# A change to a kernel

A Trainium2 kernel in Tile for eight cores. Each change is traced through the code before it is run; then its result is given, and at the end why.

## The inputs

From the reference program:

~~~python
kernel_name = 'mk_macaron_d2_jaxref_r8_6e575e'
~~~

The reference program's inputs, by name, type and shape, before any split over the cores:

~~~text
L0_attn_x: bfloat16 [1, 2048, 128]
L0_attn_Wq: bfloat16 [256, 128]
L0_attn_Wkv_down: bfloat16 [64, 128]
L0_attn_Wk_up: bfloat16 [256, 64]
L0_attn_Wv_up: bfloat16 [256, 64]
L0_attn_Wo: bfloat16 [128, 256]
L0_ffn_Wr: bfloat16 [128, 8]
L0_ffn_br: bfloat16 [8]
L0_ffn_W1: bfloat16 [8, 128, 512]
L0_ffn_b1: bfloat16 [8, 512]
L0_ffn_W2: bfloat16 [8, 512, 256]
L0_ffn_b2: bfloat16 [8, 256]
L0_ffn_W3: bfloat16 [8, 256, 128]
L0_ffn_b3: bfloat16 [8, 128]
L1_attn_Wqkv: bfloat16 [128, 384]
L1_attn_Wo: bfloat16 [128, 128]
L1_ffn_router_w: bfloat16 [32, 128]
L1_ffn_router_bias: bfloat16 [32]
L1_ffn_gate_w: bfloat16 [32, 128, 128]
L1_ffn_up_w: bfloat16 [32, 128, 128]
L1_ffn_down_w: bfloat16 [32, 128, 128]
L1_ffn_sgate_w: bfloat16 [512, 128]
L1_ffn_sup_w: bfloat16 [512, 128]
L1_ffn_sdown_w: bfloat16 [128, 512]
~~~

## The kernel

This version passes the check below.

~~~python
import numpy as np
import concourse.bass as bass
from concourse import mybir
BF = mybir.dt.bfloat16
F32 = mybir.dt.float32
FH = mybir.dt.float16
U32 = mybir.dt.uint32
ACT = mybir.ActivationFunctionType
ALU = mybir.AluOpType
AX = mybir.AxisListType
EV = (1, 3, 5, 7)
GROUPS = [list(range(8))]
SHIFT0 = 40.0
SC0 = 32 ** -0.5
SC1 = 8 ** -0.5
LMIN, LMAX = 1e-30, 1e25
def input_shard_spec():
    m = ("core_a", "core_b", "hbm")
    return {
        "L0_attn_x": (None, m, None),
        "L1_ffn_gate_w": (m, None, None),
        "L1_ffn_up_w": (m, None, None),
        "L1_ffn_down_w": (m, None, None),
    }
def _consts():
    c = np.zeros((128, 152), np.float32)
    c[:, :128] = np.eye(128)
    c[np.arange(128), 128 + np.arange(128) // 8] = 1.0
    c[:, 144:152] = np.arange(8)
    return c
def _rope():
    inv = 1.0 / 10000.0 ** (np.arange(0, 8, 2, dtype=np.float32) / 8)
    fr = np.outer(np.arange(2048, dtype=np.float32), inv).astype(np.float32)
    emb = np.concatenate([fr, fr], -1)
    cos, sin = np.cos(emb), np.sin(emb)
    out = np.zeros((8, 128, 2, 2, 128), np.float32)
    for r in range(8):
        for a in range(2):
            tok = r * 256 + 2 * np.arange(128) + a
            for p in range(128):
                out[r, p, a, 0] = cos[tok, p % 8]
                out[r, p, a, 1] = sin[tok, p % 8]
    return out.reshape(8 * 128, 512)
class K:
    def __init__(self, tc, ins, outs, pools):
        self.tc, self.nc, self.ins, self.out = tc, tc.nc, ins, outs[0]
        self.safe = self.warm = False
        self.pend = []
        self.wp, self.sp, self.pt, self.pp, self.dp = pools
    def sc(self):
        return self.pp.tile([128, 512], F32, tag="sc", name="sc", bufs=3)
    def acc(self):
        return self.pp.tile([128, 512], F32, tag="acc", name="acc", bufs=2)
    def warmup(self, inst, n):
        if not self.warm:
            return
        with self.tc.high_priority(offset=-3000):
            for _ in range(n):
                j = self.nc.tensor.matmul(self.pj[:], lhsT=self.junk[:, 0:128], rhs=self.junk[:], start=True, stop=True)
                self.tc.add_manual_dep(j.ins, inst.ins.name,
                                       mybir.DependencyInfo(mybir.DependencyClass.Sync, mybir.DependencyReason.DATA), reason="warm")
    def warmtile(self):
        self.pj = self.acc()
        self.warm = True
        yield 0.1
    def good(self, rl, off, n):
        if self.safe:
            return
        nc = self.nc
        c = self.sp.tile([128, 16], F32, tag="gc", name="gc")
        nc.gpsimd.tensor_scalar(c[:, 0:n], rl, LMIN, LMAX, op0=ALU.max, op1=ALU.min)
        nc.vector.tensor_tensor(self.flag[:, off:off + n], c[:, 0:n], rl, ALU.is_equal)
    def ballot(self):
        self.exchange(self.flags[:], self.flag[:])
        yield 0.1
    def verdict(self):
        nc = self.nc
        ps = self.pp.tile([128, 512], F32, tag="sc", name="pf", bufs=3)
        nc.tensor.matmul(ps[0:1, 0:384], lhsT=self.idone[:], rhs=self.flags[:].rearrange("p r c -> p (r c)"), start=True, stop=True)
        n = self.sp.tile([1, 1], F32, tag="nbad", name="nbad")
        nc.vector.tensor_reduce(n[:], ps[0:1, 0:384], AX.X, ALU.add)
        self.bad = self.const([1, 1], mybir.dt.int32, "bad")
        nc.vector.tensor_scalar(self.bad[:], n[:], float(384 * 128), None, op0=ALU.not_equal)
        yield 0.1
    def misc(self, shape=(128, 512), dt=F32):
        return self.pp.tile(list(shape), dt, tag="misc", name="misc", bufs=3)
    def scm(self, shape=(128, 512), dt=F32):
        return self.pp.tile(list(shape), dt, tag="sc", name="scm", bufs=3)
    def const(self, shape, dt, name):
        return self.wp.tile(shape, dt, name=name, tag=name)
    def after(self, inst, anchor):
        self.tc.add_manual_dep(inst.ins, anchor.ins.name,
                               mybir.DependencyInfo(mybir.DependencyClass.NoSync, mybir.DependencyReason.DATA), reason="issue order")
        return inst
    def load(self):
        nc, ins = self.nc, self.ins
        pid = nc.gpsimd.partition_id()
        self.x = self.const([128, 2, 128], F32, "x")
        xb = self.sp.tile([128, 2, 128], BF, tag="xnf0", name="xb", bufs=1)
        nc.sync.dma_start(out=xb[:], in_=ins["L0_attn_x"][0].rearrange("(p a) d -> p a d", a=2))
        cst = self.const([128, 152], F32, "cst")
        nc.scalar.dma_start(out=cst[:], in_=nc.inline_tensor(_consts(), name="cst_tab")[:, :])
        self.cst = cst
        self.idf = cst[:, 0:128]
        self.iota8 = cst[:, 144:152]
        self.bp = self.const([128, 896], BF, "bp")
        nc.vector.memset(self.bp[:], 0.0)
        self.mpad = [self.const([128, 128], FH, f"mpad{a}") for a in range(2)]
        for a in range(2):
            nc.vector.memset(self.mpad[a][:], 0.0)
        self.mhalf = self.const([128, 1], F32, "mhalf")
        nc.gpsimd.memset(self.mhalf[:], -0.5)
        self.wr = self.const([128, 8], BF, "wr")
        nc.sync.dma_start(out=self.wr[:], in_=ins["L0_ffn_Wr"][:, :])
        self.br = self.const([128, 8], BF, "br")
        nc.sync.dma_start(out=self.br[:], in_=ins["L0_ffn_br"][:].partition_broadcast(128))
        nc.scalar.dma_start(out=self.bp[0:8, 0:512], in_=ins["L0_ffn_b1"][:, :])
        nc.scalar.dma_start(out=self.bp[0:8, 512:768], in_=ins["L0_ffn_b2"][:, :])
        nc.scalar.dma_start(out=self.bp[0:8, 768:896], in_=ins["L0_ffn_b3"][:, :])
        self.w1 = self.const([128, 8, 512], BF, "w1")
        self.w2 = self.const([128, 8, 4, 256], BF, "w2")
        self.w3 = self.const([128, 8, 2, 128], BF, "w3")
        w1 = ins["L0_ffn_W1"].rearrange("e d f -> d e f")
        w2 = ins["L0_ffn_W2"].rearrange("e (p c) g -> p e c g", c=4)
        w3 = ins["L0_ffn_W3"].rearrange("e (p c) d -> p e c d", c=2)
        for i in range(2):
            nc.sync.dma_start(out=self.w1[:, 4 * i:4 * i + 4], in_=w1[:, 4 * i:4 * i + 4])
        def ld(q, shape, src, name):
            t = self.const(shape, BF, name)
            q.dma_start(out=t[:], in_=src)
            return t
        self.kvd = ld(nc.scalar, [64, 128], ins["L0_attn_Wkv_down"][:, :], "kvd")
        self.wq = ld(nc.scalar, [32, 8, 128], ins["L0_attn_Wq"].rearrange("(h i) d -> i h d", i=32), "wq")
        self.wku = ld(nc.scalar, [32, 8, 64], ins["L0_attn_Wk_up"].rearrange("(h i) d -> i h d", i=32), "wku")
        for i in range(4):
            nc.sync.dma_start(out=self.w2[:, 2 * i:2 * i + 2], in_=w2[:, 2 * i:2 * i + 2])
        nc.sync.dma_start(out=self.w3[:], in_=w3)
        self.raw = {}
        self.raw["g"] = ld(nc.sync, [128, 4, 128], ins["L1_ffn_gate_w"].rearrange("e h d -> h e d"), "rawg")
        self.raw["u"] = ld(nc.sync, [128, 4, 128], ins["L1_ffn_up_w"].rearrange("e h d -> h e d"), "rawu")
        self.raw["d"] = ld(nc.sync, [128, 4, 128], ins["L1_ffn_down_w"].rearrange("e d h -> d e h"), "rawd")
        self.wvu = ld(nc.sync, [32, 8, 64], ins["L0_attn_Wv_up"].rearrange("(h i) d -> i h d", i=32), "wvu")
        self.wo0 = ld(nc.sync, [128, 256], ins["L0_attn_Wo"][:, :], "wo0")
        self.rw = ld(nc.sync, [32, 128], ins["L1_ffn_router_w"][:, :], "rw")
        self.rb = ld(nc.sync, [128, 32], ins["L1_ffn_router_bias"][:].partition_broadcast(128), "rb")
        self.sraw = {}
        self.sraw["g"] = ld(nc.sync, [128, 4, 128], ins["L1_ffn_sgate_w"].rearrange("(s h) d -> h s d", s=4), "srawg")
        self.sraw["u"] = ld(nc.sync, [128, 4, 128], ins["L1_ffn_sup_w"].rearrange("(s h) d -> h s d", s=4), "srawu")
        self.sraw["d"] = ld(nc.sync, [128, 4, 128], ins["L1_ffn_sdown_w"].rearrange("d (s h) -> d s h", s=4), "srawd")
        self.wqkv = ld(nc.sync, [128, 384], ins["L1_attn_Wqkv"][:, :], "wqkv")
        self.wo1 = ld(nc.sync, [128, 128], ins["L1_attn_Wo"][:, :], "wo1")
        self.rope = self.const([128, 2, 2, 128], F32, "rope")
        self.pid = pid
        nc.vector.tensor_copy(self.x[:], xb[:])
        self.idb = self.const([128, 128], BF, "idb")
        nc.vector.tensor_copy(self.idb[:], self.idf)
        self.idh = self.const([128, 128], FH, "idh")
        nc.vector.tensor_copy(self.idh[:], self.idf)
        self.wr32 = self.const([128, 8], F32, "wr32")
        nc.vector.tensor_copy(self.wr32[:], self.wr[:])
        self.mine0 = [self.const([128, 194], FH, f"mine0{a}") for a in range(2)]
        self.mine1 = [self.const([128, 272], FH, f"mine1{a}") for a in range(2)]
        self.qp = [self.const([128, 8, 128], FH, f"qp{a}") for a in range(2)]
        self.lat = [self.const([128, 8, 194], FH, f"lat{a}") for a in range(2)]
        self.kv1 = [self.const([128, 8, 272], FH, f"kv1{a}") for a in range(2)]
        self.flag = self.const([128, 48], FH, "flag")
        self.flags = self.const([128, 8, 48], FH, "flags")
        self.idone = self.const([128, 1], FH, "idone")
        nc.gpsimd.memset(self.idone[:], 1.0)
        self.mineo = [self.const([128, 128], BF, f"mineo{a}") for a in range(2)]
        self.ev = self.const([128, 8, 2, 128], BF, "ev")
    def init1(self):
        nc = self.nc
        for a in range(2):
            for i in (nc.gpsimd.memset(self.mine0[a][64:128, 0:128], 1.0),
                      nc.gpsimd.memset(self.mine0[a][:, 192:194], 1.0),
                      nc.gpsimd.memset(self.qp[a][64:128], -SHIFT0 / 64)):
                self.after(i, self.lastpow)
    def init2(self):
        nc = self.nc
        tab = nc.inline_tensor(_rope(), name="rope_tab")
        p = self.lastpow
        self.after(nc.gpsimd.dma_start(out=self.rope[:].rearrange("p a b c -> p (a b c)"), in_=tab[bass.ds(self.pid * 128, 128), :]), p)
        for a in range(2):
            self.after(nc.gpsimd.memset(self.mine1[a][:, 128:272], 1.0), p)
        self.m16 = self.const([128, 16, 128], FH, "m16")
        self.after(nc.gpsimd.tensor_copy(self.m16[:], self.cst[:, 128:144].unsqueeze(2).to_broadcast([128, 16, 128])), p)
    def prep0(self):
        nc = self.nc
        self.kvdT = self.const([128, 64], BF, "kvdT")
        ps = self.misc((128, 1024), BF)
        nc.tensor.transpose(ps[:, 0:64], self.kvd[:], self.idb[0:64, 0:64])
        nc.vector.tensor_copy(self.kvdT[:], ps[:, 0:64])
        self.A2 = self.const([128, 8, 64], FH, "A2")
        pa = self.misc()
        for h in range(8):
            nc.tensor.matmul(pa[:, 64 * h:64 * h + 64], lhsT=self.wq[:, h, :], rhs=self.wku[:, h, :], start=True, stop=True)
        nc.vector.tensor_scalar_mul(self.A2[:], pa[:].rearrange("p (h c) -> p h c", h=8), SC0)
    def prep1(self):
        nc = self.nc
        po = self.misc((128, 1024), BF)
        for h in range(8):
            self.after(nc.tensor.transpose(po[0:32, 128 * h:128 * h + 128], self.wo0[:, 32 * h:32 * h + 32], self.idb[:]), self.anchor)
        yield 1.2
        woT = self.const([32, 8, 128], BF, "woT")
        nc.vector.tensor_copy(woT[:], po[0:32, :].rearrange("p (h d) -> p h d", h=8))
        self.B = self.const([128, 4, 128], FH, "B")
        for j in range(2):
            pb = self.misc()
            for c in range(4):
                h = 2 * c + j
                nc.tensor.matmul(pb[64 * j:64 * j + 64, 128 * c:128 * c + 128], lhsT=self.wvu[:, h, :], rhs=woT[:, h, :], start=True, stop=True)
            nc.vector.tensor_copy(self.B[64 * j:64 * j + 64].rearrange("p c d -> p (c d)"), pb[64 * j:64 * j + 64, :])
            yield 1
        self.wrot = self.const([128, 2, 16, 2, 4], BF, "wrot")
        wv = self.wqkv[:, 0:256].rearrange("p (s h b c) -> p (s h) b c", s=2, h=16, b=2)
        ro = self.wrot[:].rearrange("p s h b c -> p (s h) b c")
        self.after(nc.vector.tensor_scalar_mul(ro[:, :, 0, :], wv[:, :, 1, :], -1.0), self.anchord)
        self.after(nc.vector.tensor_copy(ro[:, :, 1, :], wv[:, :, 0, :]), self.anchord)
    def prep2(self):
        nc = self.nc
        ps = self.misc((128, 32), BF)
        self.after(nc.tensor.transpose(ps[:], self.rw[:], self.idb[0:32, 0:32]), self.anchor)
        self.rwT = self.const([128, 32], F32, "rwT")
        nc.vector.tensor_copy(self.rwT[:], ps[:])
        self.wT, self.wS = {}, {}
        own = {}
        for nm in ("g", "u", "d"):
            ps = self.misc((128, 4, 128), BF)
            for i in range(4):
                self.after(nc.tensor.transpose(ps[:, i, :], self.raw[nm][:, i, :], self.idb[:]), self.anchor)
            own[nm] = self.sp.tile([128, 4, 128], BF, tag="us1" if nm == "d" else "us0", name="own", bufs=2)
            nc.vector.tensor_copy(own[nm][:], ps[:])
            yield 0.8
        for nm in ("g", "u", "d"):
            self.wT[nm] = self.const([128, 32, 128], BF, "wT" + nm)
            self.exchange(self.wT[nm][:].rearrange("p (r e) t -> p r (e t)", r=8), own[nm][:].rearrange("p e t -> p (e t)"))
            yield 2
        for nm in ("g", "u", "d"):
            ps = self.misc((128, 4, 128), BF)
            for i in range(4):
                self.after(nc.tensor.transpose(ps[:, i, :], self.sraw[nm][:, i, :], self.idb[:]), self.anchor)
            self.wS[nm] = self.const([128, 4, 128], BF, "wS" + nm)
            nc.vector.tensor_copy(self.wS[nm][:], ps[:])
            yield 0.8
    def W(self, nm, k):
        return self.wT[nm][:, k, :] if k < 32 else self.wS[nm][:, k - 32, :]
    def ln(self, a, dt):
        nc = self.nc
        x = self.x[:, a, :]
        st = self.sp.tile([128, 6], F32, tag="st" + str(a), name="st", bufs=1)
        mv = self.sp.tile([128, 2], F32, tag="mv" + str(a), name="mv", bufs=1)
        self.warmup(nc.vector.bn_stats(st[:], x), 4)
        nc.vector.bn_aggr(mv[:], st[:])
        ve = self.sp.tile([128, 1], F32, tag="ve" + str(a), name="ve", bufs=1)
        nc.vector.tensor_scalar_add(ve[:], mv[:, 1:2], 1e-5)
        rs = self.sp.tile([128, 1], F32, tag="rs" + str(a), name="rs", bufs=1)
        self.lastpow = nc.gpsimd.tensor_tensor(rs[:], ve[:], self.mhalf[:], ALU.pow)
        xn = self.sp.tile([128, 128], dt, tag="xn" + ("f" if dt == F32 else "b") + str(a), name="xn", bufs=1)
        nc.vector.tensor_scalar(xn[:], x, mv[:, 0:1], rs[:], op0=ALU.subtract, op1=ALU.mult)
        return xn
    def ln_T(self, a, router, al):
        nc = self.nc
        xT = self.sp.tile([128, 128], FH, tag="xT" + str(a), name="xT", bufs=1)
        if router:
            xn = self.ln(a, F32)
            yield 2.0
            ps = al((128, 128))
            nc.tensor.transpose(ps[:], xn[:], self.idf)
            x32 = self.sp.tile([128, 128], F32, tag="x32" + str(a), name="x32", bufs=1)
            nc.vector.tensor_copy(x32[:], ps[:])
            nc.vector.tensor_copy(xT[:], x32[:])
            yield 0.7
            return xT, x32
        xn = self.ln(a, FH)
        yield 2.0
        ps = al((128, 128), FH)
        nc.tensor.transpose(ps[:], xn[:], self.idh[:])
        nc.vector.tensor_copy(xT[:], ps[:])
        yield 0.7
        return xT
    def f0(self, a, al):
        nc = self.nc
        xT, x32 = yield from self.ln_T(a, True, al)
        pl = al((128, 8))
        nc.tensor.matmul(pl[:], lhsT=x32[:], rhs=self.wr32[:], start=True, stop=True)
        lg = self.sp.tile([128, 8], F32, tag="lg" + str(a), name="lg", bufs=1)
        nc.vector.tensor_add(lg[:], pl[:], self.br[:])
        m8 = self.sp.tile([128, 8], F32, tag="m8" + str(a), name="m8", bufs=1)
        nc.vector.max(m8[:], lg[:])
        i8 = self.sp.tile([128, 8], U32, tag="i8" + str(a), name="i8", bufs=1)
        nc.vector.max_index(i8[:], m8[:], lg[:])
        f8 = self.sp.tile([128, 1], F32, tag="f8" + str(a), name="f8", bufs=1)
        nc.vector.tensor_copy(f8[:], i8[:, 0:1])
        mp = self.mpad[a]
        nc.vector.tensor_scalar(mp[:, 0:8], self.iota8, f8[:], None, op0=ALU.is_equal)
        yield 1.5
        pt = al((128, 128), FH)
        nc.tensor.transpose(pt[:], mp[:], self.idh[:])
        mT = self.sp.tile([128, 128], FH, tag="mT" + str(a), name="mT", bufs=1)
        nc.vector.tensor_copy(mT[:], pt[:])
        mb = self.sp.tile([128, 8, 128], FH, tag="mb" + str(a), name="mb", bufs=1)
        for q in range(2):
            pb = al((128, 4, 128))
            for e in range(4):
                nc.tensor.matmul(pb[:, e, :], lhsT=mp[:, 4 * q + e:4 * q + e + 1].to_broadcast([128, 128]), rhs=self.idh[:], start=True, stop=True)
            nc.scalar.activation(mb[:, 4 * q:4 * q + 4], pb[:], ACT.Copy)
        xm = self.sp.tile([128, 8, 128], FH, tag="xm" + str(a), name="xm", bufs=1)
        nc.vector.tensor_tensor(xm[:], xT[:].unsqueeze(1).to_broadcast([128, 8, 128]), mb[:], ALU.mult)
        yield 2
        p1 = al((128, 4, 128))
        w1 = self.w1[:].rearrange("p e (f c) -> p e c f", c=4)
        bp1 = self.bp[:, 0:512].rearrange("p (f c) -> p c f", c=4)
        for c in range(4):
            nc.tensor.matmul(p1[:, c, :], lhsT=bp1[:, c, :], rhs=mT[:], start=True, stop=False)
            for e in range(8):
                nc.tensor.matmul(p1[:, c, :], lhsT=w1[:, e, c, :], rhs=xm[:, e, :], start=False, stop=e == 7)
            yield 0.6
        h1 = self.sp.tile([128, 4, 128], FH, tag="h1" + str(a), name="h1", bufs=1)
        self.warmup(nc.scalar.activation(h1[:], p1[:], ACT.Gelu), 3)
        p2 = al((128, 2, 128))
        w2 = self.w2[:].rearrange("p e c (f k) -> p e c k f", k=2)
        bp2 = self.bp[:, 512:768].rearrange("p (f k) -> p k f", k=2)
        nc.tensor.matmul(p2[:, 0, :], lhsT=bp2[:, 0, :], rhs=mT[:], start=True, stop=False, skip_group_check=True)
        nc.tensor.matmul(p2[:, 1, :], lhsT=bp2[:, 1, :], rhs=mT[:], start=False, stop=False, skip_group_check=True)
        for q in range(4):
            h1m = self.sp.tile([128, 2, 4, 128], FH, tag="h1m" + str(a), name="h1m", bufs=2)
            nc.vector.tensor_tensor(h1m[:], h1[:].unsqueeze(1).to_broadcast([128, 2, 4, 128]),
                                    mb[:, 2 * q:2 * q + 2].unsqueeze(2).to_broadcast([128, 2, 4, 128]), ALU.mult)
            for ee in range(2):
                e = 2 * q + ee
                for k in range(2):
                    for c in range(4):
                        nc.tensor.matmul(p2[:, k, :], lhsT=w2[:, e, c, k, :], rhs=h1m[:, ee, c, :], start=False,
                                         stop=e == 7 and c == 3, skip_group_check=True)
            yield 1.2
        h2 = self.sp.tile([128, 2, 128], FH, tag="h2" + str(a), name="h2", bufs=1)
        self.warmup(nc.scalar.activation(h2[:], p2[:], ACT.Gelu), 3)
        h2m = self.sp.tile([128, 8, 2, 128], FH, tag="h2m" + str(a), name="h2m", bufs=1)
        nc.vector.tensor_tensor(h2m[:], h2[:].unsqueeze(1).to_broadcast([128, 8, 2, 128]),
                                mb[:].unsqueeze(2).to_broadcast([128, 8, 2, 128]), ALU.mult)
        yield 1.5
        py = al((128, 128))
        nc.tensor.matmul(py[:], lhsT=mT[:], rhs=self.bp[:, 768:896], start=True, stop=False)
        for e in range(8):
            for k in range(2):
                self.lastl3 = nc.tensor.matmul(py[:], lhsT=h2m[:, e, k, :], rhs=self.w3[:, e, k, :], start=False, stop=e == 7 and k == 1)
        self.lastres = nc.vector.scalar_tensor_tensor(self.x[:, a, :], py[:], 0.5, self.x[:, a, :], op0=ALU.mult, op1=ALU.add)
        yield 1.3
    def exchange(self, dst, src, pat="R p f -> S p R f"):
        with self.tc.collective(replica_groups=GROUPS, shared_outs=[dst], sems=1) as cc:
            (recv,) = cc.sems
            cc.remote_dma_broadcast_einops(dst, src, remote_sem=recv, repeat=pat)
            cc.wait_inc(recv, 16, acquire=[dst])
    def qkv0(self, a, al):
        nc = self.nc
        xT = yield from self.ln_T(a, False, al)
        ps = al((128, 192))
        nc.tensor.matmul(ps[0:64, 0:128], lhsT=self.kvdT[:], rhs=xT[:], start=True, stop=True)
        nc.tensor.matmul(ps[:, 128:192], lhsT=xT[:], rhs=self.kvdT[:], start=True, stop=True)
        m = self.mine0[a]
        nc.vector.tensor_copy(m[0:64, 0:128], ps[0:64, 0:128])
        nc.vector.tensor_copy(m[:, 128:192], ps[:, 128:192])
        self.exchange(self.lat[a][:], m[:])
        qp = self.qp[a]
        for j in range(2):
            pq = al((64, 512))
            for i in range(4):
                nc.tensor.matmul(pq[:, 128 * i:128 * i + 128], lhsT=self.A2[:, 4 * j + i, :], rhs=xT[:], start=True, stop=True)
            nc.scalar.activation(qp[0:64, 4 * j:4 * j + 4].rearrange("p h t -> p (h t)"), pq[:], ACT.Copy)
            yield 0.7
    def attn0(self, a, half=None):
        nc = self.nc
        qp = self.qp[a]
        if half != 1:
            self.ac[a] = [self.acc() for _ in range(2)]
        acc = self.ac[a]
        n0, n1 = (0, 32) if half is None else (16 * half, 16 * half + 16)
        def score(n):
            kh, r, j = n // 16, n // 2 % 8, n % 2
            sc = self.sc()
            nc.tensor.matmul(sc[:], lhsT=self.lat[kh][:, r, 0:128],
                             rhs=qp[:, 4 * j:4 * j + 4].rearrange("p h t -> p (h t)"), start=True, stop=True)
            pT = self.pt.tile([128, 512], BF, tag="pT", name="pT")
            nc.scalar.activation(pT[:], sc[:], ACT.Exp)
            return pT
        def av(n, pT):
            kh, r, j = n // 16, n // 2 % 8, n % 2
            for i in range(4):
                nc.tensor.matmul(acc[j][:, 65 * i:65 * i + 65], lhsT=pT[:, 128 * i:128 * i + 128], rhs=self.lat[kh][:, r, 128:193],
                                 start=n < 2 and i == 0, stop=n >= 30, skip_group_check=True)
        yield from self.pipe(n1, score, av, n0)
    def safe_attn(self, nh, scale, lhs, kf, rhs4, vf, width, acc):
        nc = self.nc
        m = self.sp.tile([128, 16], F32, tag="sm", name="sm")
        for h in range(nh):
            mx = self.sp.tile([128, 4], F32, tag="smx", name="smx")
            for g in range(4):
                sc = self.sc()
                nc.tensor.matmul(sc[:], lhsT=lhs(h), rhs=rhs4(g // 2, g % 2), start=True, stop=True)
                nc.vector.tensor_reduce(mx[:, g:g + 1], sc[:], AX.X, ALU.max)
            nc.vector.tensor_reduce(m[:, h:h + 1], mx[:], AX.X, ALU.max, negate=True)
        for j in range(nh // 4):
            dg = self.sp.tile([128, 4, 128], F32, tag="th", name="dg", bufs=2)
            for i in range(4):
                nc.vector.tensor_scalar_mul(dg[:, i, :], self.idf, m[:, 4 * j + i:4 * j + i + 1])
            for n in range(16):
                kh, r = n // 8, n % 8
                sc = self.sc()
                for i in range(4):
                    v = sc[:, 128 * i:128 * i + 128]
                    nc.tensor.matmul(v, lhsT=kf(kh, r), rhs=lhs(4 * j + i), start=True, stop=False)
                    nc.tensor.matmul(v, lhsT=self.ones32[:], rhs=dg[:, i, :], start=False, stop=True)
                pT = self.pt.tile([128, 512], BF, tag="pT", name="pT")
                nc.scalar.activation(pT[:], sc[:], ACT.Exp, scale=scale)
                for i in range(4):
                    dst, first = acc(4 * j + i)
                    nc.tensor.matmul(dst, lhsT=pT[:, 128 * i:128 * i + 128], rhs=vf(4 * j + i, kh, r),
                                     start=n == 0 and first, stop=n == 15, skip_group_check=True)
        yield 0.1
    def attn0s(self, a):
        acc = self.ac[a] = [self.acc() for _ in range(2)]
        return self.safe_attn(
            8, 1.0, lambda h: self.qp[a][0:64, h, :], lambda kh, r: self.lat[kh][0:64, r, 0:128],
            lambda kh, g: self.lat[kh][0:64, 4 * g:4 * g + 4, 0:128], lambda h, kh, r: self.lat[kh][:, r, 128:193], 65,
            lambda h: (acc[h // 4][:, 65 * (h % 4):65 * (h % 4) + 65], h % 4 == 0))
    def attn1s(self, a):
        acc = self.ac[a] = self.acc()
        return self.safe_attn(
            16, SC1, lambda h: self.qm[a][:, h, :], lambda kh, r: self.kv1[kh][:, r, 0:128],
            lambda kh, g: self.kv1[kh][:, 4 * g:4 * g + 4, 0:128], lambda h, kh, r: self.kv1[kh][:, r, 128 + 9 * h:137 + 9 * h], 9,
            lambda h: (acc[:, 9 * h:9 * h + 9], h == 0))
    def run_safe(self):
        nc = self.nc
        self.safe, self.warm = True, False
        m = self.misc
        xb = self.sp.tile([128, 2, 128], BF, tag="xnf0", name="xb", bufs=1)
        nc.sync.dma_start(out=xb[:], in_=self.ins["L0_attn_x"][0].rearrange("(p a) d -> p a d", a=2))
        nc.vector.tensor_copy(self.x[:], xb[:])
        self.ones32 = self.const([128, 128], F32, "ones32")
        nc.vector.memset(self.ones32[:], 1.0)
        steps = [(lambda a=a, f=f: f(a)) for f in (
            lambda a: self.f0(a, m), lambda a: self.qkv0(a, m), self.attn0s, lambda a: self.tail0(a, m),
            lambda a: self.f0(a, m), lambda a: self.f1(a, m, m), lambda a: self.qkv1(a, m), self.attn1s,
            lambda a: self.tail1(a, m), lambda a: self.f1(a, m, m, True)) for a in range(2)]
        for st in steps:
            for _ in st():
                pass
    def pipe(self, n, score, av, n0=0):
        for k in range(n0, n):
            self.pend.append((av, k, score(k)))
            if len(self.pend) > 2:
                self.flush(2)
            yield 0.5
    def flush(self, keep=0):
        while len(self.pend) > keep:
            av, k, pT = self.pend.pop(0)
            av(k, pT)
    def tail0(self, a, al):
        nc = self.nc
        self.flush()
        acc = self.ac[a]
        rl = self.sp.tile([128, 2, 4], F32, tag="rl" + str(a), name="rl", bufs=1)
        o = self.sp.tile([128, 2, 4, 64], FH, tag="o0" + str(a), name="o0", bufs=1)
        for j in range(2):
            av = acc[j][:, 0:260].rearrange("p (i c) -> p i c", c=65)
            nc.vector.reciprocal(rl[:, j], av[:, :, 64])
            nc.vector.tensor_tensor(o[:, j], av[:, :, 0:64], rl[:, j].unsqueeze(2).to_broadcast([128, 4, 64]), ALU.mult)
        self.good(rl[:].rearrange("p j i -> p (j i)"), 8 * a, 8)
        of = o[:].rearrange("p j i c -> p (j i c)")
        pt = al((128, 4, 128), FH)
        for c in range(4):
            nc.tensor.transpose(pt[:, c, :], of[:, 128 * c:128 * c + 128], self.idh[:])
        oT = self.sp.tile([128, 4, 128], FH, tag="oT" + str(a), name="oT", bufs=1)
        nc.vector.tensor_copy(oT[:], pt[:])
        py = al((128, 128))
        for c in range(4):
            nc.tensor.matmul(py[:], lhsT=oT[:, c, :], rhs=self.B[:, c, :], start=c == 0, stop=c == 3)
        nc.vector.tensor_add(self.x[:, a, :], py[:], self.x[:, a, :])
        yield 2.5
    def f1(self, a, al, gal, last=False, silu=True):
        ual = self.misc
        nc = self.nc
        xT, x32 = yield from self.ln_T(a, True, al)
        pl = al((128, 32))
        nc.tensor.matmul(pl[:], lhsT=x32[:], rhs=self.rwT[:], start=True, stop=True)
        lg = self.sp.tile([128, 32], F32, tag="lg1" + str(a), name="lg1", bufs=1)
        nc.vector.tensor_add(lg[:], pl[:], self.rb[:])
        m8 = self.sp.tile([128, 8], F32, tag="m8" + str(a), name="m8", bufs=1)
        nc.vector.max(m8[:], lg[:])
        nm = self.sp.tile([128, 1], F32, tag="nm" + str(a), name="nm", bufs=1)
        nc.vector.tensor_scalar_mul(nm[:], m8[:, 0:1], -1.0)
        ex = self.sp.tile([128, 32], F32, tag="ex" + str(a), name="ex", bufs=1)
        z = self.sp.tile([128, 1], F32, tag="z" + str(a), name="z", bufs=1)
        nc.scalar.activation(ex[:], lg[:], ACT.Exp, bias=nm[:], accum_out=z[:])
        es = self.sp.tile([128, 32], F32, tag="es" + str(a), name="es", bufs=1)
        s = self.sp.tile([128, 1], F32, tag="s" + str(a), name="s", bufs=1)
        nc.vector.scalar_tensor_tensor(es[:], lg[:], m8[:, 3:4], ex[:], op0=ALU.is_ge, op1=ALU.mult, accum_out=s[:])
        dn = self.sp.tile([128, 1], F32, tag="dn" + str(a), name="dn", bufs=1)
        nc.vector.scalar_tensor_tensor(dn[:], z[:], 1e-12, s[:], op0=ALU.mult, op1=ALU.max)
        rd = self.sp.tile([128, 1], F32, tag="rd" + str(a), name="rd", bufs=1)
        nc.vector.reciprocal(rd[:], dn[:])
        w = self.sp.tile([128, 32], FH, tag="w" + str(a), name="w", bufs=1)
        nc.vector.tensor_scalar_mul(w[:], es[:], rd[:])
        def gate(g):
            pg = gal((128, 4, 128))
            for i in range(4):
                nc.tensor.matmul(pg[:, i, :], lhsT=self.W("g", 4 * g + i), rhs=xT[:], start=True, stop=True)
            return pg
        pgs = [gate(g) for g in range(2)] if silu else []
        yield 2.2
        pw = al((32, 128), FH)
        nc.tensor.transpose(pw[:], w[:], self.idh[:])
        wT = self.sp.tile([32, 128], FH, tag="wT" + str(a), name="wT", bufs=1)
        nc.vector.tensor_copy(wT[:], pw[:])
        wd = self.dp.tile([32, 128], FH, tag="wd", name="wd")
        nc.sync.dma_start(out=wd[:], in_=wT[:])
        wb = self.wp.tile([128, 32, 128], FH, tag=f"wb{a}", name="wb")
        for i in range(2):
            nc.sync.dma_start(out=wb[:, 16 * i:16 * i + 16].rearrange("p e t -> p (e t)"),
                              in_=wd[16 * i:16 * i + 16].rearrange("e t -> (e t)").partition_broadcast(128))
        sg = self.sp.tile([128, 36, 128], FH, tag="sg" + str(a), name="sg", bufs=1)
        def up(g):
            v = sg[:, 4 * g:4 * g + 4]
            pu = ual((128, 4, 128))
            for i in range(4):
                nc.tensor.matmul(pu[:, i, :], lhsT=self.W("u", 4 * g + i), rhs=xT[:], start=True, stop=True)
            if silu and g in EV:
                us = self.sp.tile([128, 4, 128], FH, tag="us" + str(a), name="us", bufs=2)
                nc.scalar.activation(us[:], pu[:], ACT.Copy)
                nc.vector.tensor_tensor(v, us[:], v, ALU.mult)
            else:
                nc.vector.tensor_tensor(v, pu[:], v, ALU.mult)
        for g in range(9):
            v = sg[:, 4 * g:4 * g + 4]
            pg = pgs[g] if g < len(pgs) else gate(g)
            if silu:
                nc.scalar.activation(v, pg[:], ACT.Silu)
                if g:
                    up(g - 1)
            else:
                th = self.sp.tile([128, 4, 128], F32, tag="th", name="th", bufs=2)
                nc.scalar.activation(th[:], pg[:], ACT.Tanh, scale=0.5)
                nc.vector.scalar_tensor_tensor(v, th[:], 1.0, pg[:], op0=ALU.add, op1=ALU.mult)
                up(g)
                yield 1.4 if last else 0.8
        if silu:
            up(8)
            yield 7.5
            yield "down"
        else:
            yield 1.5 if last else 1
        for g in range(8):
            v = sg[:, 4 * g:4 * g + 4]
            eng = nc.gpsimd if g in ((0, 4) if a == 1 or last else (0, 2, 4, 6)) else nc.vector
            eng.tensor_tensor(v, wb[:, 4 * g:4 * g + 4], v, ALU.mult)
        yield 4 if last and not silu else 1.5
        py = self.misc((128, 128))
        for i, k in enumerate(list(range(32, 36)) + [4 * g + i for g in (1, 2, 3, 5, 6, 7, 0, 4) for i in range(4)]):
            nc.tensor.matmul(py[:], lhsT=sg[:, k, :], rhs=self.W("d", k), start=i == 0, stop=i == 35)
            if i % 4 == 3:
                yield 0.5 if silu or last else 0.25
        yield 0.3
        if last and silu and not self.safe:
            yield from self.verdict()
        xv = self.x[:, a, :]
        ov = self.mineo[a][:] if last else xv
        nc.vector.scalar_tensor_tensor(ov, py[:], 0.5 if silu else 0.25, xv, op0=ALU.mult, op1=ALU.add)
        if last:
            self.exchange(self.ev[:, :, a, :], self.mineo[a][:])
            nc.sync.dma_start(out=self.out[0].rearrange("(r p a) d -> a p r d", r=8, a=2)[a], in_=self.ev[:, :, a, :])
    def qkv1(self, a, al):
        nc = self.nc
        xT = yield from self.ln_T(a, False, al)
        ps = al((128, 2, 2, 128))
        for s in range(2):
            nc.tensor.matmul(ps[:, 0, s, :], lhsT=self.wqkv[:, 128 * s:128 * s + 128], rhs=xT[:], start=True, stop=True)
            nc.tensor.matmul(ps[:, 1, s, :], lhsT=self.wrot[:, s].rearrange("p h b c -> p (h b c)"), rhs=xT[:], start=True, stop=True)
        t1 = self.sp.tile([128, 2, 128], F32, tag="t1" + str(a), name="t1", bufs=1)
        t2 = self.sp.tile([128, 2, 128], F32, tag="t2" + str(a), name="t2", bufs=1)
        nc.vector.tensor_tensor(t1[:], ps[:, 0], self.rope[:, a, 0].unsqueeze(1).to_broadcast([128, 2, 128]), ALU.mult)
        nc.vector.tensor_tensor(t2[:], ps[:, 1], self.rope[:, a, 1].unsqueeze(1).to_broadcast([128, 2, 128]), ALU.mult)
        m = self.mine1[a]
        nc.vector.tensor_add(m[:, 0:128], t1[:, 1], t2[:, 1])
        pv = al((128, 128))
        nc.tensor.matmul(pv[:], lhsT=xT[:], rhs=self.wqkv[:, 256:384], start=True, stop=True)
        nc.vector.tensor_copy(m[:, 128:272].rearrange("p (h c) -> p h c", c=9)[:, :, 0:8], pv[:].rearrange("p (h c) -> p h c", c=8))
        self.exchange(self.kv1[a][:], m[:])
        qT = self.sp.tile([128, 128], FH, tag="qT" + str(a), name="qT", bufs=1)
        nc.vector.tensor_add(qT[:], t1[:, 0], t2[:, 0])
        qm = self.sp.tile([128, 16, 128], FH, tag="qm" + str(a), name="qm", bufs=1)
        self.tc_low = self.tc.high_priority(offset=-700)
        self.tc_low.__enter__()
        for eng, i0, n in ((nc.vector, 0, 8), (nc.gpsimd, 8, 4), (nc.gpsimd, 12, 4)) if a == 0 else ((nc.vector, 0, 12), (nc.gpsimd, 12, 4)):
            eng.tensor_tensor(qm[:, i0:i0 + n], qT[:].unsqueeze(1).to_broadcast([128, n, 128]), self.m16[:, i0:i0 + n], ALU.mult)
        self.tc_low.__exit__(None, None, None)
        self.qm[a] = qm
        yield 2.5
    def attn1(self, a, kh):
        nc = self.nc
        kv = self.kv1[kh]
        qm = self.qm[a]
        if kh == 0:
            self.ac[a] = self.acc()
        acc = self.ac[a]
        def score(n):
            r, b = n // 4, n % 4
            sc = self.sc()
            nc.tensor.matmul(sc[:], lhsT=kv[:, r, 0:128], rhs=qm[:, 4 * b:4 * b + 4].rearrange("p h t -> p (h t)"), start=True, stop=True)
            pT = self.pt.tile([128, 512], BF, tag="pT", name="pT")
            nc.scalar.activation(pT[:], sc[:], ACT.Exp, scale=SC1)
            return pT
        def av(n, pT):
            r, b = n // 4, n % 4
            for i in range(4):
                h = 4 * b + i
                nc.tensor.matmul(acc[:, 9 * h:9 * h + 9], lhsT=pT[:, 128 * i:128 * i + 128],
                                 rhs=kv[:, r, 128 + 9 * h:128 + 9 * h + 9],
                                 start=kh == 0 and r == 0 and h == 0, stop=kh == 1 and r == 7, skip_group_check=True)
        yield from self.pipe(32, score, av)
    def tail1(self, a, al):
        nc = self.nc
        self.flush()
        acc = self.ac[a]
        av = acc[:, 0:144].rearrange("p (h c) -> p h c", c=9)
        rl = self.sp.tile([128, 16], F32, tag="rl1" + str(a), name="rl1", bufs=1)
        nc.vector.reciprocal(rl[:], av[:, :, 8])
        o = self.sp.tile([128, 16, 8], FH, tag="o1" + str(a), name="o1", bufs=1)
        nc.vector.tensor_tensor(o[:], av[:, :, 0:8], rl[:].unsqueeze(2).to_broadcast([128, 16, 8]), ALU.mult)
        self.good(rl[:], 16 + 16 * a, 16)
        yield 0.6
        pt = al((128, 128), FH)
        nc.tensor.transpose(pt[:], o[:].rearrange("p h c -> p (h c)"), self.idh[:])
        oT = self.sp.tile([128, 128], FH, tag="oT1" + str(a), name="oT1", bufs=1)
        nc.vector.tensor_copy(oT[:], pt[:])
        yield 0.4
        py = al((128, 128))
        nc.tensor.matmul(py[:], lhsT=oT[:], rhs=self.wo1[:], start=True, stop=True)
        nc.vector.tensor_add(self.x[:, a, :], py[:], self.x[:, a, :])
        yield 0.4
    def prep(self):
        self.init1()
        self.prep0()
        yield 1
    def prepb(self):
        self.init2()
        yield from self.prep1()
        yield from self.prep2()
    def mark(self):
        self.anchor = self.lastl3
        self.anchord = self.lastres
        yield 0.1
    def run(self):
        self.qm, self.ac = {}, {}
        self.load()
        junk = self.junk = self.const([128, 512], BF, "junk")
        nc = self.nc
        nc.vector.memset(junk[:], 0.0)
        pj = self.acc()
        for _ in range(14):
            nc.tensor.matmul(pj[:], lhsT=junk[:, 0:128], rhs=junk[:], start=True, stop=True)
        m, s = self.misc, self.scm
        T = {
            "Z": ([], lambda: []),
            "F0": ([("Z", 0)], lambda: [self.f0(0, m), self.mark(), self.qkv0(0, m)]),
            "F1": ([("Z", 7)], lambda: [self.f0(1, s)]),
            "Q1": ([("F1", 0)], lambda: [self.qkv0(1, m)]),
            "P0": ([("Z", 7)], lambda: [self.prep()]),
            "P": ([("Q1", 0)], lambda: [self.prepb()]),
            "A00": ([("F0", 1), ("F1", 0)], lambda: [self.attn0(0, 0)]),
            "A0": ([("A00", 0), ("Q1", 2)], lambda: [self.attn0(0, 1)]),
            "A1": ([("A0", 0)], lambda: [self.attn0(1)]),
            "C0": ([("A0", 1.1), ("P", 0)], lambda: [self.tail0(0, m), self.f0(0, m), self.f1(0, m, m, False, False), self.qkv1(0, m)]),
            "C1": ([("A1", 0)], lambda: [self.tail0(1, s), self.warmtile(), self.f0(1, s), self.f1(1, s, s), self.qkv1(1, m)]),
            "B0": ([("C0", 0), ("C1.down", 0)], lambda: [self.attn1(0, 0)]),
            "B1": ([("C1", 3), ("B0", 0)], lambda: [self.attn1(0, 1)]),
            "B2": ([("B1", 0)], lambda: [self.attn1(1, 0), self.attn1(1, 1)]),
            "D0": ([("B1", 1.1)], lambda: [self.tail1(0, m), self.f1(0, m, m, True, False)]),
            "D1": ([("B2", 0)], lambda: [self.warmtile(), self.tail1(1, m), self.ballot(), self.f1(1, m, s, True)]),
        }
        with self.tc.manual_schedule(engines={mybir.EngineType.Activation}):
            self.sched(T)
        bad = nc.values_load(self.bad[:], min_val=0, max_val=1)
        with self.tc.If(bad != 0):
            self.run_safe()
    def sched(self, T):
        done, live = {}, {}
        pe, left = None, False
        while sum(k in done for k in T) < len(T):
            for k, (deps, mk) in T.items():
                if k not in done and k not in live and all(d in done for d, _ in deps):
                    live[k] = [max([done[d] + o for d, o in deps] + [0.0]), mk(), 0]
            k = min(live, key=lambda n: live[n][0])
            st = live[k]
            try:
                if not st[1]:
                    done[k] = st[0]
                    del live[k]
                    continue
                if k == "A00" and pe is None:
                    pe = self.tc.manual_schedule(engines={mybir.EngineType.PE})
                    pe.__enter__()
                if k == "C0" and pe is not None and not left:
                    left = True
                    pe.__exit__(None, None, None)
                    pe = None
                if k == "B0" and pe is None:
                    self.warm = False
                    pe = self.tc.manual_schedule(engines={mybir.EngineType.PE})
                    pe.__enter__()
                if k == "C1" and st[2] == 3 and "C0" not in done:
                    st[0] = live["C0"][0] + 0.01
                    continue
                if k == "C1" or (k == "C0" and st[2] == 3):
                    with self.tc.high_priority(offset=600 if k == "C1" else 1200):
                        step = next(st[1][st[2]])
                else:
                    step = next(st[1][st[2]])
                if step == "down":
                    done[k + ".down"] = st[0]
                    if k == "C1" and "C0" in done:
                        st[0] = max(st[0], done["C0"]) + 1.5
                else:
                    st[0] += step
            except StopIteration:
                st[2] += 1
                if st[2] == len(st[1]):
                    done[k] = st[0]
                    del live[k]
        if pe is not None:
            pe.__exit__(None, None, None)
def kernel(tc, ins, outs):
    with (
        tc.tile_pool(name="wp", bufs=1) as wp,
        tc.tile_pool(name="sp", bufs=2) as sp,
        tc.tile_pool(name="pt", bufs=5) as pt,
        tc.tile_pool(name="pp", bufs=1, space=bass.MemoryType.PSUM) as pp,
        tc.tile_pool(name="dp", bufs=2, space=bass.MemoryType.DRAM) as dp,
    ):
        K(tc, ins, outs, (wp, sp, pt, pp, dp)).run()
~~~

## The check

Each version is built for the chip and then run in the instruction-level simulator with its race detector on. The run must end, and the outputs must be finite and agree with the reference within bounds. A version can fail by a data race, a semaphore race, a deadlock, NaN or inf, wrong values, a read of memory that it has not written, or a refusal by the build. The simulator fills memory that was never written with NaN and refuses most reads of bytes that still belong to an earlier tile. Tile gives a tile its slot at its first write; tiles of one tag take their slots in the order in which the code first writes them, while other ready work may be reordered; a deadlock over slots is found when the kernel is built.

## Change 1, to the kernel above

~~~diff
--- before.py
+++ after.py
@@ -8,7 +8,7 @@
 ACT = mybir.ActivationFunctionType
 ALU = mybir.AluOpType
 AX = mybir.AxisListType
-EV = (1, 3, 5, 7)
+EV = (2, 5)
 GROUPS = [list(range(8))]
 SHIFT0 = 40.0
 SC0 = 32 ** -0.5
@@ -46,6 +46,7 @@
         self.tc, self.nc, self.ins, self.out = tc, tc.nc, ins, outs[0]
         self.safe = self.warm = False
         self.pend = []
+        self.cold = False
         self.wp, self.sp, self.pt, self.pp, self.dp = pools
     def sc(self):
         return self.pp.tile([128, 512], F32, tag="sc", name="sc", bufs=3)
@@ -59,6 +60,9 @@
                 j = self.nc.tensor.matmul(self.pj[:], lhsT=self.junk[:, 0:128], rhs=self.junk[:], start=True, stop=True)
                 self.tc.add_manual_dep(j.ins, inst.ins.name,
                                        mybir.DependencyInfo(mybir.DependencyClass.Sync, mybir.DependencyReason.DATA), reason="warm")
+    def hot(self, n):
+        for _ in range(n):
+            self.nc.tensor.matmul(self.pj[:], lhsT=self.junk[:, 0:128], rhs=self.junk[:], start=True, stop=True)
     def warmtile(self):
         self.pj = self.acc()
         self.warm = True
@@ -252,10 +256,8 @@
         mv = self.sp.tile([128, 2], F32, tag="mv" + str(a), name="mv", bufs=1)
         self.warmup(nc.vector.bn_stats(st[:], x), 4)
         nc.vector.bn_aggr(mv[:], st[:])
-        ve = self.sp.tile([128, 1], F32, tag="ve" + str(a), name="ve", bufs=1)
-        nc.vector.tensor_scalar_add(ve[:], mv[:, 1:2], 1e-5)
         rs = self.sp.tile([128, 1], F32, tag="rs" + str(a), name="rs", bufs=1)
-        self.lastpow = nc.gpsimd.tensor_tensor(rs[:], ve[:], self.mhalf[:], ALU.pow)
+        self.lastpow = nc.gpsimd.tensor_scalar(rs[:], mv[:, 1:2], 1e-5, -0.5, op0=ALU.add, op1=ALU.pow)
         xn = self.sp.tile([128, 128], dt, tag="xn" + ("f" if dt == F32 else "b") + str(a), name="xn", bufs=1)
         nc.vector.tensor_scalar(xn[:], x, mv[:, 0:1], rs[:], op0=ALU.subtract, op1=ALU.mult)
         return xn
@@ -449,6 +451,9 @@
     def pipe(self, n, score, av, n0=0):
         for k in range(n0, n):
             self.pend.append((av, k, score(k)))
+            if len(self.pend) == 3 and self.cold:
+                self.cold = False
+                self.hot(4)
             if len(self.pend) > 2:
                 self.flush(2)
             yield 0.5
@@ -490,6 +495,8 @@
         nc.vector.max(m8[:], lg[:])
         nm = self.sp.tile([128, 1], F32, tag="nm" + str(a), name="nm", bufs=1)
         nc.vector.tensor_scalar_mul(nm[:], m8[:, 0:1], -1.0)
+        if last and not silu:
+            yield 0.8
         ex = self.sp.tile([128, 32], F32, tag="ex" + str(a), name="ex", bufs=1)
         z = self.sp.tile([128, 1], F32, tag="z" + str(a), name="z", bufs=1)
         nc.scalar.activation(ex[:], lg[:], ACT.Exp, bias=nm[:], accum_out=z[:])
@@ -528,7 +535,7 @@
             if silu and g in EV:
                 us = self.sp.tile([128, 4, 128], FH, tag="us" + str(a), name="us", bufs=2)
                 nc.scalar.activation(us[:], pu[:], ACT.Copy)
-                nc.vector.tensor_tensor(v, us[:], v, ALU.mult)
+                (nc.gpsimd if last else nc.vector).tensor_tensor(v, us[:], v, ALU.mult)
             else:
                 nc.vector.tensor_tensor(v, pu[:], v, ALU.mult)
         for g in range(9):
@@ -554,12 +561,12 @@
             v = sg[:, 4 * g:4 * g + 4]
             eng = nc.gpsimd if g in ((0, 4) if a == 1 or last else (0, 2, 4, 6)) else nc.vector
             eng.tensor_tensor(v, wb[:, 4 * g:4 * g + 4], v, ALU.mult)
-        yield 4 if last and not silu else 1.5
+        yield 3 if last and not silu else 1.5
         py = self.misc((128, 128))
         for i, k in enumerate(list(range(32, 36)) + [4 * g + i for g in (1, 2, 3, 5, 6, 7, 0, 4) for i in range(4)]):
             nc.tensor.matmul(py[:], lhsT=sg[:, k, :], rhs=self.W("d", k), start=i == 0, stop=i == 35)
             if i % 4 == 3:
-                yield 0.5 if silu or last else 0.25
+                yield 0.25 if not last and not silu else 0.75 if last and not silu else 0.5
         yield 0.3
         if last and silu and not self.safe:
             yield from self.verdict()
@@ -628,14 +635,20 @@
         o = self.sp.tile([128, 16, 8], FH, tag="o1" + str(a), name="o1", bufs=1)
         nc.vector.tensor_tensor(o[:], av[:, :, 0:8], rl[:].unsqueeze(2).to_broadcast([128, 16, 8]), ALU.mult)
         self.good(rl[:], 16 + 16 * a, 16)
+        if self.warm:
+            self.hot(2)
         yield 0.6
         pt = al((128, 128), FH)
         nc.tensor.transpose(pt[:], o[:].rearrange("p h c -> p (h c)"), self.idh[:])
         oT = self.sp.tile([128, 128], FH, tag="oT1" + str(a), name="oT1", bufs=1)
         nc.vector.tensor_copy(oT[:], pt[:])
+        if self.warm:
+            self.hot(1)
         yield 0.4
         py = al((128, 128))
         nc.tensor.matmul(py[:], lhsT=oT[:], rhs=self.wo1[:], start=True, stop=True)
+        if self.warm:
+            self.hot(2)
         nc.vector.tensor_add(self.x[:, a, :], py[:], self.x[:, a, :])
         yield 0.4
     def prep(self):
@@ -706,6 +719,7 @@
                     pe = None
                 if k == "B0" and pe is None:
                     self.warm = False
+                    self.cold = True
                     pe = self.tc.manual_schedule(engines={mybir.EngineType.PE})
                     pe.__enter__()
                 if k == "C1" and st[2] == 3 and "C0" not in done:
@@ -721,7 +735,7 @@
                     if k == "C1" and "C0" in done:
                         st[0] = max(st[0], done["C0"]) + 1.5
                 else:
-                    st[0] += step
+                    st[0] += step * (1.5 if k == "D0" and st[0] < done["B1"] + 9 else 1)
             except StopIteration:
                 st[2] += 1
                 if st[2] == len(st[1]):
~~~

### Trace

1. The diff, hunk by hunk.
- `EV = (2, 5)`: which `up` groups go through ACT and an `us` tile (tag `us0`/`us1`, bufs 2).
- `self.cold = False`: a new flag.
- `hot(n)`: n matmuls into `self.pj` (PSUM tag `acc`, bufs 2) from `junk`.
- `ln`: `ve` is removed; `rs` comes from a GpSimd `tensor_scalar` over `mv[:, 1:2]`.
- `pipe`: `hot(4)` once, when three scores are pending and `cold` is set.
- `f1`: an extra `yield 0.8` in D0; the `us` product goes to GpSimd when `last`; two changed yields.
- `tail1`: `hot(2)`, `hot(1)`, `hot(2)` under `self.warm`.
- `sched`: sets `cold` at B0; scales D0 steps by 1.5 up to B1+9.

2. `EV`. In `up(g)`, g=2 and g=5 now fill `us` by `nc.scalar.activation(us[:], pu[:], ACT.Copy)`; 1, 3 and 7 now go through `nc.vector.tensor_tensor(v, pu[:], v, ALU.mult)`, which has one PSUM input and one SBUF input. Of two PSUM inputs the chip would read the second as zeros; here `v` is a slice of `sg` in SBUF. Two `us` tiles are requested per call against bufs 2. Groups 0, 4, 6 and 8 keep the vector form.

3. The GpSimd product. Does `(nc.gpsimd if last else nc.vector).tensor_tensor(v, us[:], v, ALU.mult)` touch PSUM? The Trainium skill's PSUM page forbids GpSimd any PSUM operand. `us` is from `self.sp` and `v` from `sg`, both SBUF and FH, all of shape [128, 4, 128]. The only PSUM operand, `pu`, is read by ACT beforehand. The later `wb` product on g=2 and g=5 runs on vector and depends on `v` through the tracked tile, so Tile adds the wait.

4. `ln`. `nc.gpsimd.tensor_scalar(rs[:], mv[:, 1:2], 1e-5, -0.5, op0=ALU.add, op1=ALU.pow)` yields (var + 1e-5)^-0.5, the same value as before. `mv` is written by `bn_aggr` just before, in SBUF, F32. The two-op GpSimd form already occurs in `good` (max, min), and `pow` on GpSimd in the removed line; the exact pair is not printed elsewhere, so its acceptance is the small residue here. `self.lastpow` is still an instruction, so `self.after(i, self.lastpow)` in `init1`/`init2` works. `mhalf` is still written and merely unread; `ve` has no other reader.

5. `acc` tiles outside `run_safe`, in first-write order: t1 the start-up `pj`; t2, t3 attn0(0); t4, t5 attn0(1); t6 the C1 `warmtile`; t7 `ac[0]` of B0; t8 `ac[1]` of B2; t9 the D1 `warmtile`. Two slots.

6. `hot(4)` in B0: is `self.pj` still a live tile? B0 needs `("C1.down", 0)`, and C1 runs `warmtile` and `f0` before that `f1`, so `pj` is t6, first written by the `warmup` in `ln`. At B0's start `pend` is empty, since `tail0(1)` flushed it. Trips: k=0 length 1, k=1 length 2, k=2 length 3. Then `hot(4)` comes before `self.flush(2)`, hence before t7's first write by `av(0)`. t6 is still held; t7 takes the other slot, freed by `tail0(1)`'s reads of t4 and t5. After this t6 has no access, because `self.warm = False` stops the warmups and `cold` is cleared. So t8 can follow into t6's slot.

7. Can `hot(4)` close a cycle with PE in manual order? It waits at most on earlier t6 warmups, which hang on vector and ACT work traced earlier in C0 and C1. ACT is also in trace order, and those activations precede B0's Exps. No edge runs backward.

8. `hot` in `tail1`. D0's `tail1(0)` is traced from B1+1.1 to about B1+3.2, when `warm` is False: none is emitted. D1 runs `warmtile()` first, so `pj` is t9 and `warm` is True. `hot(2)` is t9's first write; while t8 is still read by `tail1(1)`, t9 can take t7's slot. t7's last readers are the reciprocal and product of `tail1(0)`, traced far earlier. The instruction order then is hot(2), transpose, hot(1), matmul, hot(2): none writes `pt`, `py` or t8. These are complete start/stop matmuls into their own bank, and no engine reads them. In `run_safe`, `warm` is False.

9. D0's new length. Counting from B1: start 1.1; scaled 0.6, 0.4, 0.4 reach 3.2; 2.0 gives 6.2; 0.7 gives 7.25; 0.8 gives 8.45; 2.2 gives 11.75. Unscaled then: nine times 1.4 reach 24.35, 1.5 gives 25.85, 3 gives 28.85. The `py` groups run from 28.85 to 34.85; the residual and exchange come at 35.9. B2 has 64 trips of 0.5, ending at 32. So D0's end now overlaps D1, which it did not before (about 30.3).

10. Does that overlap lock up `misc` (3 slots)? D0's `py` is held from 28.85. D1 writes `pt` at 32.7, `py` at 33.1 and the `ln_T` transpose at 35.6. D0's last `py` matmul, at 34.85, precedes that transpose in PE order. The only thing left before release is `nc.vector.scalar_tensor_tensor(ov, py[:], ...)`, and vector is not manual. Even if the third D1 tile had to reuse that exact slot, the vector read depends only on earlier PE work. The two others are freed by vector reads at once.

11. Exchange order. `ballot` at about 33.5 now precedes D0's `ev` exchange at 35.9, in the same order on all eight cores. `flag` needs columns 0–47: `tail0` writes 0–15, `tail1(0)` 16–31, `tail1(1)` 32–47, all traced before `ballot`. `ev[:, :, 0, :]` and `flags` are separate tiles, each acquired through its own `wait_inc`. The output DMA for a=0 comes after its exchange, and D1's `wd` DMA is traced later still, near 38.5.

12. Remaining yields. The `yield 0.8` splits `nm` from the Exp; `nm0`, `m80` and `lg10` have no other user while D0 is alive. In `sched`, `done["B1"]` is read only for D0, which becomes live only after B1; the "down" string takes the other branch.

13. Weighing. No step found a missing wait, a recycled tile or an unordered write. The riskiest new access is `hot(2)` writing t9 while t8 is unread; `tail1(0)`'s early reads of t7, which free the other slot, close it. The residual doubt is the builder's view of the GpSimd add-and-pow pair and unseen scheduler effects of the D0/D1 overlap. The forecast is a pass.

Verdict before the run: it passes the check (chance of passing: 87 in 100).

### Result

The version was refused by the build.

~~~text
AssertionError: tensor_scalar on nc.gpsimd: op0=add and op1=pow must each be one of bypass, add, subtract, mult, max, min, is_equal, is_gt, is_ge, is_le, is_lt, the Pool engine's TENSOR_SCALAR op set (neuron-cc: NCC_IXCG966 "Instruction engine check failed (Pool)"; a bit-vector op pair is a Vector-engine-only form there, NCC_IBIR766). not_equal and the bit-vector ops run on nc.vector.tensor_scalar; divide, pow, mod and abs_max on neither engine's tensor_scalar
~~~

## Trying a fix

Step 4 left the acceptance of the pair open, and the build settles it. The message admits only bypass, add, subtract, mult, max, min and five comparisons for each of op0 and op1 of a tensor_scalar on nc.gpsimd, and it says that pow is taken by neither engine's tensor_scalar. The line that sets `self.lastpow` in `ln`, rewritten by the change, has op0=add, which is allowed, and op1=pow, which is not. The first call of `f0` reaches it through `ln`. The removed line used pow in `nc.gpsimd.tensor_tensor`, a form that the passing version builds. A repair can therefore supply pow as a tensor_tensor with `self.mhalf` as exponent, and the sum with 1e-5 ahead of it. Moving the line to nc.vector would meet the same refusal. Keeping the sum on nc.gpsimd retains the change's aim that the chain from `mv` to `rs` runs on one engine without a Vector instruction. The other nc.gpsimd tensor_scalar, in `good`, uses max and min, both allowed.

~~~diff
--- before.py
+++ after.py
@@ -258,5 +258,7 @@
         nc.vector.bn_aggr(mv[:], st[:])
         rs = self.sp.tile([128, 1], F32, tag="rs" + str(a), name="rs", bufs=1)
-        self.lastpow = nc.gpsimd.tensor_scalar(rs[:], mv[:, 1:2], 1e-5, -0.5, op0=ALU.add, op1=ALU.pow)
+        ve = self.sp.tile([128, 1], F32, tag="ve" + str(a), name="ve", bufs=1)
+        nc.gpsimd.tensor_scalar(ve[:], mv[:, 1:2], 1e-5, 0.0, op0=ALU.add, op1=ALU.add)
+        self.lastpow = nc.gpsimd.tensor_tensor(rs[:], ve[:], self.mhalf[:], ALU.pow)
         xn = self.sp.tile([128, 128], dt, tag="xn" + ("f" if dt == F32 else "b") + str(a), name="xn", bufs=1)
         nc.vector.tensor_scalar(xn[:], x, mv[:, 0:1], rs[:], op0=ALU.subtract, op1=ALU.mult)
~~~

The sum now uses add twice, the second with 0.0, and pow returns to the tensor_tensor form that the passing version builds. `ve0` and `ve1` take back the small SBUF space they had before. Tile orders the two Pool instructions through `ve`. The remaining risk is a second fault that the refusal hid: the junk matmuls of `hot` on an `acc` slot under manual PE order, or the overlap of D0 with D1. Steps 6 to 11 hold on those points, so a pass is likelier than not. Chance of passing: 80 in 100.

The patched version passed the check.

The run confirms that the refused pair was the fault, and that the rest of the change, built with it, passes the check. The patched version was not run on a chip. The patch cures the fault: the sum stays on GpSimd, as the change wanted, and the power runs as a `tensor_tensor`. It gives up the fusion into one instruction and brings back `ve`, as well as the read of `mhalf`.

## Why change 1 failed

The deciding rule comes from the build's message: an op is admitted per instruction form, and GpSimd's `tensor_scalar` does not admit the power. Operands and memory play no part, since `mv` and `rs` are SBUF tiles. Before the change the line was protected because it expressed the power as a `tensor_tensor`, with the exponent read from the `mhalf` tile of -0.5.

On a chip. The build refuses this version, so no program exists and nothing reaches a chip.

The trace in hindsight. Step 4 went wrong. It reached the right line, then took "The two-op GpSimd form already occurs in `good` (max, min), and `pow` on GpSimd in the removed line" as support. Those are two different instructions, and neither shows `pow` in `tensor_scalar`. The step noted that the exact pair is printed nowhere and left it as "the small residue".

The printed code held a hint: the kernel kept a whole tile `mhalf`, filled with -0.5, and a separate vector add that feeds the power in `tensor_tensor`. The op list itself is in the message.

Step 13 forecast a pass, which was wrong, although it listed the add-and-pow pair as a remaining doubt. It named `hot(2)` as the riskiest access, which was not the deciding place. The patched version keeps that access and passes; steps 6, 8 and 10, on the `acc` and `misc` slots, hold.

To carry over. When a change moves an op into another instruction, check that op against that instruction's own op list for the engine it runs on. Here `pow` is accepted in `tensor_tensor` on GpSimd and refused in `tensor_scalar`, on GpSimd and on Vector alike.
